# A change to a kernel

A Trainium2 kernel in raw Bass. Each change is traced through the code before it is run; then its result is given, and at the end why.

## The inputs

From the reference program:

~~~python
kernel_name = 'mk_gnn_ffn_d1_gnn_r8_402da1'
_drawn_inputs = setup_inputs
def setup_inputs(seed: int=0):
    np.random.seed(seed)
    _w = jnp.asarray
    def _rec_inputs():
        import jax
        import jax.numpy as jnp
        _gk = jax.random.key(seed)
        x = -0.0002117 + 1 * jax.random.normal(jax.random.fold_in(_gk, 1), (12500, 256), jnp.float32)
        src = jax.random.randint(jax.random.fold_in(_gk, 2), (200000,), 0, 12500, jnp.int32)
        dst = jnp.minimum((12500 * jax.random.uniform(jax.random.fold_in(_gk, 3), (200000,)) ** 2.0).astype(jnp.int32), 99999)
        _o = jnp.argsort(dst, stable=True)
        src = src[_o]
        dst = dst[_o]
        return (x, src, dst)
    x, src, dst = _rec_inputs()
    def _L0_gnn_setup():
        import jax, jax.numpy as jnp
        import numpy as np
        MEM_LEN = 12500
        Z_DIM = 256
        K = 7
        NUM_EDGES = 62500
        key = jax.random.key(seed)
        k1, k2, k3, k4, k5 = jax.random.split(key, 5)
        mems = jax.random.normal(k1, (MEM_LEN, Z_DIM), dtype=jnp.float32)
        r = jax.random.normal(k2, (1, Z_DIM), dtype=jnp.float32)
        W = jax.random.normal(k3, (Z_DIM, Z_DIM), dtype=jnp.float32) / np.sqrt(Z_DIM)
        y = jax.random.randint(k4, (1,), 0, MEM_LEN, dtype=jnp.int32)
        edge_index = jax.random.randint(k5, (2, NUM_EDGES), 0, MEM_LEN, dtype=jnp.int32)
        return {'mems': mems, 'r': r, 'W': W, 'y': y, 'edge_index': edge_index}
    _L0_gnn_all = _L0_gnn_setup()
    _L0_gnn_in = {k: v for k, v in _L0_gnn_all.items() if k in ('r', 'W', 'y')}
    del _L0_gnn_all
    def _L0_ffn_setup():
        import math
        import jax, jax.numpy as jnp
        import numpy as np
        CAPACITY_FACTOR = 1.25
        key = jax.random.key(seed)
        ks = jax.random.split(key, 5)
        B, L, D, F, E = (8, 1024, 256, 1024, 8)
        h = jax.random.normal(ks[0], (B, L, D), dtype=jnp.float32)
        gate_w = jax.random.normal(ks[1], (D, E), dtype=jnp.float32) * 0.02
        gate_b = jnp.zeros((E,), dtype=jnp.float32)
        w1 = jax.random.normal(ks[2], (E, D, F), dtype=jnp.float32) * (1.0 / math.sqrt(D))
        b1 = jnp.zeros((E, F), dtype=jnp.float32)
        w2 = jax.random.normal(ks[3], (E, F, D), dtype=jnp.float32) * (1.0 / math.sqrt(F))
        b2 = jnp.zeros((E, D), dtype=jnp.float32)
        return {'h': h, 'gate_w': gate_w, 'gate_b': gate_b, 'w1': w1, 'b1': b1, 'w2': w2, 'b2': b2}
    _L0_ffn_all = _L0_ffn_setup()
    _L0_ffn_in = {k: v for k, v in _L0_ffn_all.items() if k in ('gate_w', 'gate_b', 'w1', 'b1', 'w2', 'b2')}
    del _L0_ffn_all
    return {'x': x, 'src': src, 'dst': dst, 'L0_gnn_r': _L0_gnn_in['r'], 'L0_gnn_W': _L0_gnn_in['W'], 'L0_gnn_y': _L0_gnn_in['y'], 'L0_ffn_gate_w': _L0_ffn_in['gate_w'], 'L0_ffn_gate_b': _L0_ffn_in['gate_b'], 'L0_ffn_w1': _L0_ffn_in['w1'], 'L0_ffn_b1': _L0_ffn_in['b1'], 'L0_ffn_w2': _L0_ffn_in['w2'], 'L0_ffn_b2': _L0_ffn_in['b2']}
def setup_inputs(seed=0):
    import zlib
    import numpy as np
    out = dict(_drawn_inputs(seed))
    spreads = {'L0_ffn_gate_b': (0.0, 0.1), 'L0_ffn_b1': (0.0, 0.633), 'L0_ffn_b2': (0.0, 0.446)}
    factors = {'L0_gnn_r': 8.0}
    for name, (base, spread) in spreads.items():
        noise = np.random.default_rng([zlib.crc32(name.encode()), seed]).standard_normal(out[name].shape)
        drawn = base * np.exp(spread * noise) if base else spread * noise
        out[name] = jnp.asarray(drawn.astype(out[name].dtype))
    for name, factor in factors.items():
        out[name] = (out[name] * factor).astype(out[name].dtype)
    return out
~~~

## The kernel

This version passes the check below. Parts that the changes do not touch are left out, as marked.

~~~python
import concourse.bass as bass
from concourse import mybir
from contextlib import ExitStack
F32, I32, BF16 = mybir.dt.float32, mybir.dt.int32, mybir.dt.bfloat16
ALU = mybir.AluOpType
ACT = mybir.ActivationFunctionType
AX = mybir.AxisListType
P = 128
STOP_AT = None
def build(nc, x, src, dst, gnn_r, gnn_w, yidx, gate_w, gate_b, w1, b1, w2, b2, out, dbg=None):
    N, D = x.shape
    E = src.shape[0]
    KD = D // P
    NW = -(-N // P)
    LAST = N - (NW - 1) * P
# ... lines 16 to 22 left out
    FULL = E // P
    FB = FULL // P
    PAD_DST = 16384
    FAR = 1048576.0
# ... lines 27 to 30 left out
    ZC = 14
    NZC = NW // ZC
    U = ZC // 2
    NU = NW // U
    DVE_WIN = (NZC - 1) * U
    DVE_NORM = [i for i in range(ZC) if i % 3 == 1]
    ACT_NORM = [i for i in range(ZC) if i % 3 != 1]
    ACT_WIN = NW - DVE_WIN
    NE = gate_w.shape[1]
    F = w1.shape[2]
# ... lines 41 to 46 stand in the diff
    PC = 2 * NCH
    FB2 = FT // 2
    assert NCH % 2 == 0 and FB2 == 4 and KD == 2
    ARENA = 20096
    ctx = ExitStack()
    with ctx:
        def sb(name, shape, dt=F32):
            return ctx.enter_context(nc.sbuf_tensor(name, shape, dt))
        def sem(name):
            return ctx.enter_context(nc.semaphore(name))
        def dram(name, shape, dt=F32):
            return nc.dram_tensor(name, shape, dt, kind="Internal").ap()
        bank = [ctx.enter_context(nc.psum_tensor(f"bank{i}", [P, 512], F32)) for i in range(8)]
        up_bank = [bank[2], bank[3], bank[6], bank[7]]
        def turn_bank(j):
# ... lines 62 to 69 stand in the diff
        iota_b = sb("iota_b", [P, P], BF16)
        ident = sb("ident", [P, P])
        ones = sb("ones", [P, P])
# ... lines 73 to 79 stand in the diff
        win_i = sb("win_i", [P, NW], I32)
        win_f = sb("win_f", [P, NW])
        rep_rel = sb("rep_rel", [P, GT], BF16)
        r_rows = sb("r_rows", [P, D])
        y_i = sb("y_i", [P, 1], I32)
        y_f = sb("y_f", [P, 1])
        wy_i = sb("wy_i", [P, 1], I32)
# ... lines 87 to 89 left out
        arena = sb("arena", [P, ARENA])
        at = [0]
        def carve(shape, dt=F32):
            size = 1
            for n in shape:
                size *= n
            words = size if dt != BF16 else size // 2
            flat = arena[:, at[0]:at[0] + words]
            at[0] += words
            assert at[0] <= ARENA, (at[0], ARENA)
            if dt != F32:
                flat = flat.bitcast(dt)
            if len(shape) == 1:
                return flat
            names = "abcd"[:len(shape)]
            return flat.rearrange(f"p ({' '.join(names)}) -> p {' '.join(names)}", **dict(zip(names[1:], shape[1:])))
        gath = carve([GS, GT, D])
        at[0] = 0
# ... lines 108 to 112 left out
        at[0] = 0
# ... lines 114 to 116 left out
        at[0] = GS * GT * D
# ... lines 118 to 125 left out
        at[0] = here
        stage_f2 = carve([EB, P])
        at[0] = here
        near_row = carve([8 * P])[0:1, :]
        at[0] = here
        cross_row = carve([TILES])[0:1, :]
        at[0] = here
        sel = carve([2, GT, P])
        at[0] = here + (2 * 16 * (P + NW)) // 2
# ... lines 135 to 140 left out
        first_ring = carve([2, U], I32)
        at[0] = 0
        first_rows = carve([2, U, P])
        is_less = carve([U, P])
        diff = carve([2, U, KD, P])
        at[0] = here + GT * P * 2
        z_stat = carve([U, KD, P])
        z_back = carve([2, D])
        at[0] = here + (2 * 16 * (P + NW)) // 2
        grp_far = carve([GROUPS])
        at[0] = 0
        w1_sb = carve([2, KD, F])
        w2_sb = carve([2, FT, D])
        b2_rows = carve([NE, D])
        gnnw_sb = carve([KD, D])
        gatew_sb = carve([KD, NE])
        b1_cols = carve([NE * FT])
        turn = at[0]
        x_tile = carve([U, D])
        agg_stat = carve([U, KD, P])
        at[0] = turn
# ... lines 162 to 164 left out
        gate_l = carve([NW, NE])
        gate_e = carve([NW, NE])
        gate_t = carve([NW, NE])
# ... lines 168 to 193 stand in the diff
        grp_cmp = sb("grp_cmp", [1, GROUPS])
        base_i = sb("base_i", [1, GROUPS], I32)
        bad_sum = sb("bad_sum", [1, 1])
        bad_i = sb("bad_i", [1, 1], I32)
        mine_y = sb("mine_y", [P, 1])
        r_y = sb("r_y", [P, D])
# ... lines 200 to 235 left out
        place = sb("place", [P, NW])
        kept = sb("kept", [P, NW])
# ... lines 238 to 244 stand in the diff
        taken_f = sb("taken_f", [1, NE])
        taken_i = sb("taken_i", [1, NE + 1], I32)
        S = {}
        for name in ("""edges_cleared edges_in r_in y_in consts edges_float edge_psum edges_out lims limps lim_rows bases
                     cmp_ps hist_built hist_used hist_ps mean_sum square_ok ssum dst_rows_out last_built first_ok
# ... lines 250 to 261 stand in the diff
        gathered = [sem(f"gathered{i}") for i in range(GS)]
        def tally(name):
# ... lines 264 to 266 left out
        x_last = x[(NW - 1) * P:N, :].rearrange("p (k c) -> p k c", k=KD)
        z_win = z_table.rearrange("(w p) (k c) -> p k w c", p=P, k=KD)
        @block.sync
        def _(sp):
# ... lines 271 to 274 left out
            for i, e in enumerate((dst, src)):
                rows = FULL - FB * P
# ... lines 277 to 310 left out
            sp.dma_start(gateb_sb[:, :], gate_b.rearrange("(o e) -> o e", o=1).to_broadcast([P, NE])).then_inc(S["w_small"], 16)
            sp.dma_start(b1_rows[0:NE * FT, :], b1.rearrange("e (t c) -> (e t) c", c=P)).then_inc(S["w_small"], 16)
            sp.dma_start(b2_rows, b2.rearrange("(o e) d -> o e d", o=1).to_broadcast([P, NE, D])).then_inc(S["w_small"], 16)
# ... lines 314 to 317 left out
            with sp.Fori(1, NU - 1) as q:
                for j in range(U):
                    sp.wait_ge(S["x1_ok"], q * U + (j - U + 1))
                    load_x(q * U + j, j)
            for j in range(U):
                w = NW - U + j
                n = P if w < NW - 1 else LAST
                sp.wait_ge(S["x1_ok"], w - U + 1)
# ... lines 326 to 331 stand in the diff
                sp.dma_start(xs_rows[:, slot, 0:full, :],
                             xs[bass.ds(e * CAP + c0, full * P), :].rearrange("(t p) d -> p t d", p=P)).then_inc(S[f"xs_in{slot}"], 16)
                if n % P:
                    sp.dma_start(xs_rows[0:n % P, slot, full:full + 1, :],
                                 xs[bass.ds(e * CAP + (c0 + full * P), n % P), :].rearrange("(t p) d -> p t d", t=1)).then_inc(S[f"xs_in{slot}"], 16)
                else:
                    sp.sem_inc(S[f"xs_in{slot}"], 16)
            def load_or_skip(e, c, slot, took):
                with sp.If(took > CHUNKS[c][0]):
                    load_chunk(e, c, slot)
                with sp.Else():
                    sp.sem_inc(S[f"xs_in{slot}"], 32)
            def expert_pair(q, last):
                took = [sp.value_load(taken_i[0:1, bass.ds(q * 2 + i, 1)], min_val=0, max_val=N) for i in range(3)]
                for j in range(2):
# ... lines 347 to 401 stand in the diff
            nc.gpsimd.memset(stage_i[:, 1, FB:EB, :], 0).then_inc(S["edges_cleared"], 1)
            pool.wait_ge(S["edges_cleared"], 2)
            nc.gpsimd.memset(nodes[64:P, :, NW - 1, :], 0.0).then_inc(S["edges_cleared"], 1)
            pool.wait_ge(S["edges_cleared"], 3)
            nc.gpsimd.iota(iota_i[:, :], [[1, P]], base=0, channel_multiplier=0).then_inc(S["pool_ch"], 1)
            nc.gpsimd.iota(node_i[:, :], [[P, NW]], base=0, channel_multiplier=1).then_inc(S["pool_ch"], 1)
            nc.gpsimd.iota(win_i[:, :], [[P, NW]], base=0, channel_multiplier=0).then_inc(S["pool_ch"], 1)
            nc.gpsimd.memset(zeros[:, :], 0.0).then_inc(S["pool_ch"], 1)
            nc.gpsimd.memset(ones[:, :], 1.0).then_inc(S["pool_ch"], 1)
            nc.gpsimd.memset(neg_half[:, :], -0.5).then_inc(S["pool_ch"], 1)
            pool.wait_ge(S["pool_ch"], 6)
            pool.sem_inc(S["zeroed"], 1)
            nc.gpsimd.tensor_copy(iota_b[:, :], iota_i[:, :]).then_inc(S["consts"], 1)
            nc.gpsimd.tensor_copy(node_id[:, :], node_i[:, :]).then_inc(S["consts"], 1)
# ... lines 416 to 426 left out
                    pool.sem_inc(S["tick"], 1)
                nc.gpsimd.tensor_copy(first_ring[:, half, :], first_i[:, bass.ds(q * ZC + half * U, U)]).then_inc(S["first_idx"], 1)
                pool.wait_ge(S["first_idx"], q * 2 + (half + 1))
                pool.sem_inc(S["tick"], 1)
# ... lines 431 to 440 left out
            nc.gpsimd.tensor_tensor(rstd[:, :], var2[:, :], neg_half[:, :], ALU.pow).then_inc(S["pool_ch"], 1)
            pool.wait_ge(S["pool_ch"], 7)
            nc.gpsimd.tensor_tensor(rstd[:, :], rstd[:, :], not_y[:, :], ALU.mult).then_inc(S["pool_ch"], 1)
# ... lines 444 to 456 left out
            def gather_body(q, first):
                for half in range(2):
# ... lines 459 to 461 left out
                        pool.sem_inc(S["tick"], 1)
                    take_indices(q * 32 + half * 16, half)
                    pool.wait_ge(S["idx_ok"], q * 2 + half + 1)
                    pool.sem_inc(S["tick"], 1)
                    for s in range(4):
                        slot = half * 4 + s
                        if not first:
                            pool.wait_ge(S["agg_ps"], (q - 1) * 8 + slot + 1)
                            pool.sem_inc(S["tick"], 1)
# ... lines 471 to 480 left out
            with pool.If(n_bad > 0):
                pool.wait_ge(S["agg_ps"], GROUPS)
                with pool.Fori(0, GROUPS) as g:
                    pool.wait_ge(S["rep_free"], g + 1)
                    pool.sem_inc(S["tick"], 1)
                    nc.gpsimd.tensor_copy(idx_ring[:, 0, 0:GT], src_idx[:, bass.ds(g * GT, GT)]).then_inc(S["rep_idx"], 1)
                    pool.wait_ge(S["rep_idx"], g + 1)
                    pool.sem_inc(S["tick"], 1)
                    for t in range(GT):
                        nc.gpsimd.indirect_dma_start(
                            gath[:, 0, t, :], None, z_table,
                            bass.IndirectOffsetOnAxis(ap=idx_ring[:, 0, t:t + 1], axis=0)).then_inc(S["rep_got"], 16)
# ... lines 493 to 499 stand in the diff
                nc.gpsimd.tensor_copy(to[:, half, :], frm[:, bass.ds(q * ZC + half * HZ, HZ)]).then_inc(S[s_idx], 1)
                pool.wait_ge(S[s_idx], q * 2 + half + 1)
                pool.sem_inc(S["tick"], 1)
            def send(q, first):
                for half in range(2):
                    if not first:
                        pool.wait_ge(S[f"sent{half}"], q * (16 * HZ))
                        pool.sem_inc(S["tick"], 1)
                    index_half(send_idx, put_idx, q, half, "sidx")
# ... lines 509 to 548 stand in the diff
                return nodes[:, :, w, :]
            act.wait_ge(S["shift_ok"], 1)
            with act.Fori(0, ACT_WIN // 2) as q:
# ... lines 552 to 567 left out
            with act.Fori(1, NZC) as q:
                act.wait_ge(S["z_ok"], q + 1)
                act.sem_inc(S["tick"], 1)
                for i in range(ZC):
                    act.wait_ge(S["zT_ps"], q * ZC + (i - U + 1))
                    z_tile(q * ZC + i, i % U)
            act.wait_ge(S["zeroed"], 1)
# ... lines 575 to 584 stand in the diff
            for j in range(U):
                agg_tile(j, j)
            with act.Fori(1, NU) as q:
                for j in range(U):
                    act.wait_ge(S["conv_ps"], q * U + (j - U + 1))
                    agg_tile(q * U + j, j)
            act.wait_ge(S["lnb_ok"], 1)
            def norm_tile(to, w, sm):
                nc.scalar.activation(to, node_row(w), ACT.Identity, bias=shift2[:, bass.ds(w, 1)],
                                     scale=rstd2[:, bass.ds(w, 1)]).then_inc(S[sm], 1)
            for i in ACT_NORM:
                if i >= U:
                    act.wait_ge(S["hT_ps"], i - U + 1)
                    act.sem_inc(S["tick"], 1)
                norm_tile(h_tile[:, i % U, :, :], i, "h_ok")
            with act.Fori(1, NZC) as q:
                for i in ACT_NORM:
                    act.wait_ge(S["hT_ps"], q * ZC + (i - U + 1))
                    act.sem_inc(S["tick"], 1)
                    norm_tile(h_tile[:, i % U, :, :], q * ZC + i, "h_ok")
            act.wait_ge(S["gate_in"], 1)
# ... lines 606 to 612 stand in the diff
                for half in range(2):
                    act.wait_ge(S[f"sent{half}"], q * (16 * ZC // 2))
                    act.sem_inc(S["tick"], 1)
                    for s in range(half * ZC // 2, (half + 1) * ZC // 2):
                        send_tile(q * ZC + s, s)
            act.sem_inc(S["hid_ok"], FT)
            with act.Fori(0, NE // 2) as q:
                took = [act.value_load(taken_i[0:1, bass.ds(q * 2 + i, 1)], min_val=0, max_val=N) for i in range(2)]
                act.wait_ge(S["hid_ok"], q * (PC * FT) + FT)
                nc.scalar.activation(b1_pair, b1_cols[:, bass.ds(q * (2 * FT), 2 * FT)], ACT.Copy).then_inc(S["b1_now"], 1)
                act.wait_ge(S["b1_now"], q + 1)
                act.sem_inc(S["tick"], 1)
                for j in range(2):
                    for c in range(NCH):
                        n, s = CHUNKS[c][1], j * NCH + c
                        with act.If(took[j] > CHUNKS[c][0]):
                            act.wait_ge(S["l2_ps"], q * (2 * PC) + (2 * s + 2))
                            for f in range(FT):
                                act.wait_ge(S["l1_ps"], q * (PC * FB2) + ((s + 2) * FB2 + f // 2 + 1))
                                nc.scalar.activation(hid[:, f, 0:n], up_bank[f // 2][:, f % 2 * CR:f % 2 * CR + n], ACT.Relu,
                                                     bias=b1_pair[:, j * FT + f:j * FT + f + 1]).then_inc(S["hid_ok"], 1)
                        with act.Else():
                            act.wait_ge(S["hid_ok"], q * (PC * FT) + (s + 1) * FT)
                            act.sem_inc(S["hid_ok"], FT)
        @block.vector
        def _(dve):
            ch = [0]
            def then(ins):
                ch[0] += 1
                ins.then_inc(S["dve_ch"], 1)
                dve.wait_ge(S["dve_ch"], ch[0])
# ... lines 644 to 736 left out
            for b in range(NZC, 2 * NZC):
                count_first(b // 2, b % 2)
                if b > NZC:
                    dve.wait_ge(S["shift_ok"], 1)
                    wins = slice(ACT_WIN + (b - NZC - 1) * U, ACT_WIN + (b - NZC) * U)
                    for scale, op in ((rstd, ALU.mult), (shift, ALU.add)):
                        for k in range(KD):
                            ins = nc.vector.tensor_tensor(nodes[:, k, wins, :], nodes[:, k, wins, :],
# ... lines 745 to 808 left out
            for c in range(NZC):
                dve.wait_ge(S["diff_ok"], 2 * KD * (c + 1))
                for k in range(KD):
                    rows = nodes[:, k, c * ZC:(c + 1) * ZC, :]
                    ins = nc.vector.tensor_tensor(rows, rows, dinv[:, c * ZC:(c + 1) * ZC].unsqueeze(2).to_broadcast([P, ZC, P]),
# ... lines 814 to 879 left out
                dve.sem_inc(S["rep_bad"], 1)
                dve.wait_ge(S["rep_dst"], 1)
                nc.vector.tensor_scalar(grp_far, bank[4][:, 0:GROUPS], -FAR, FAR, ALU.mult, ALU.add).then_inc(S["rep_bad"], 1)
# ... lines 883 to 905 left out
            nc.vector.tensor_copy(b1_cols, bank[4][:, 0:NE * FT]).then_inc(S["b1_ok"], 1)
# ... lines 907 to 916 left out
                dve.sem_inc(S["tick"], 1)
# ... lines 918 to 931 left out
            nc.vector.scalar_tensor_tensor(var2[:, :], gap2[:, :], 0.25, var2[:, :], ALU.mult, ALU.add).then_inc(S["var_ok"], 1)
            dve.wait_ge(S["var_ok"], 2)
            then(nc.vector.scalar_tensor_tensor(shift2[:, :], mean2[:, :], -0.5, rstd2[:, :], ALU.mult, ALU.mult))
            dve.sem_inc(S["lnb_ok"], 1)
# ... lines 936 to 939 left out
                nc.vector.tensor_copy(h_feat[:, j, :, :], bank[turn_bank(j)][:, 0:D].rearrange("p (k c) -> p k c", k=KD)).then_inc(S["hT_ok"], 1)
# ... lines 941 to 972 left out
            dve.sem_inc(S["gate_in"], 1)
# ... lines 974 to 986 left out
            dve.sem_inc(S["pick_ok"], 1)
            dve.wait_ge(S["rank_ps"], 1)
            HW = NW // 2
            for i in range(2):
                rows = slice(i * HW, (i + 1) * HW)
# ... lines 992 to 998 left out
            for i in range(2):
                rows = slice(i * HW, (i + 1) * HW)
# ... lines 1001 to 1003 left out
            then(nc.vector.tensor_reduce(place[:, :], gate_l, AX.X, ALU.add))
            then(nc.vector.tensor_scalar(expert[:, :], expert[:, :], -1.0, float(NE), ALU.mult, ALU.add))
            then(nc.vector.tensor_scalar(norm[:, :], place[:, :], float(CAP), None, ALU.is_le))
            then(nc.vector.tensor_tensor(kept[:, :], kept[:, :], norm[:, :], ALU.mult))
            then(nc.vector.tensor_tensor(weight[:, :], best[:, :], kept[:, :], ALU.mult))
            then(nc.vector.tensor_scalar(place[:, :], place[:, :], float(CAP), -1.0, ALU.min, ALU.add))
# ... lines 1010 to 1020 stand in the diff
                    dve.wait_ge(S["xT_ps"], q * PC + (s + 2))
                    dve.wait_ge(S["l1_ps"], q * (PC * FB2) + (s + 1) * FB2)
                    nc.vector.tensor_copy(xs_feat[:, s % 2, :, 0:n],
                                          bank[s % 2].rearrange("p (k c) -> p k c", k=KD)[:, :, 0:n]).then_inc(S["xT_ok"], 1)
# ... lines 1025 to 1043 stand in the diff
            with dve.Fori(0, NE // 2) as q:
                took = [dve.value_load(taken_i[0:1, bass.ds(q * 2 + i, 1)], min_val=0, max_val=N) for i in range(3)]
# ... lines 1046 to 1101 stand in the diff
            for n, (i, b0, nb) in enumerate(EDGE_TURNS):
                pe.wait_ge(S["edges_float"], i + 1)
# ... lines 1104 to 1193 left out
                nc.tensor.matmul(bank[4][:, 0:GROUPS], ones[0:1, :], grp_bad[0:1, :], start=True, stop=True).then_inc(S["rep_dst"], 1)
                pe.sem_inc(S["rep_free"], 1)
                with pe.Fori(0, GROUPS) as g:
                    pe.wait_ge(S["rep_got"], g * (16 * GT) + 16 * GT)
                    pe.sem_inc(S["tick"], 1)
# ... lines 1199 to 1206 left out
                    pe.sem_inc(S["rep_free"], 1)
            pe.wait_ge(S["w_small"], 5 * 16)
            nc.tensor.transpose(bank[4][:, 0:NE * FT], b1_rows[0:NE * FT, :], ident[0:NE * FT, 0:NE * FT]).then_inc(S["b1_ps"], 1)
# ... lines 1210 to 1257 left out
            HW = NW // 2
            for i in range(2):
                rows = pick[:, i * HW:(i + 1) * HW, :].rearrange("p w e -> p (w e)")
# ... lines 1261 to 1273 left out
            def skip_turn(q, s):
                pe.wait_ge(S["xT_ps"], q * PC + (s + 1))
                pe.sem_inc(S["xT_ps"], 1)
            def up(q, s):
                j, n = s // NCH, CHUNKS[s % NCH][1]
                pe.wait_ge(S["xT_ok"], q * PC + (s + 3))
                if s % NCH == 0:
                    pe.wait_ge(S[f"w_in{j}"], q * 32 + 32)
                for b in range(FB2):
                    pe.wait_ge(S["hid_ok"], q * (PC * FT) + (s * FT + 2 * b + 2))
# ... lines 1284 to 1286 left out
                            last = nc.tensor.matmul(up_bank[b][:, i * CR:i * CR + n], w1_sb[:, j, k, f * P:(f + 1) * P],
                                                    xs_feat[:, s % 2, k, 0:n], start=(k == 0), stop=(k == KD - 1))
# ... lines 1289 to 1299 stand in the diff
            pe.wait_ge(S["routed"], 1)
            pe.sem_inc(S["xT_ps"], 1)
            pe.sem_inc(S["l1_ps"], 2 * FB2)
            pe.sem_inc(S["l2_ps"], 2)
            def turn_or_skip(q, s, took):
                with pe.If(took > CHUNKS[s % NCH][0]):
# ... lines 1306 to 1309 left out
            with pe.Fori(0, NE // 2) as q:
                took = [pe.value_load(taken_i[0:1, bass.ds(q * 2 + i, 1)], min_val=0, max_val=N) for i in range(3)]
                for s in range(PC):
                    inside = s % NCH < NCH - 1
                    with pe.If(took[s // NCH] > CHUNKS[s % NCH][0]):
                        up(q, s)
                        if inside:
                            turn_or_skip(q, s + 1, took[s // NCH])
                        down(q, s)
                    with pe.Else():
                        pe.wait_ge(S["l2_ps"], q * (2 * PC) + (2 * s + 2))
                        pe.sem_inc(S["l1_ps"], FB2)
                        pe.sem_inc(S["l2_ps"], 2)
                        if inside:
# ... lines 1324 to 1331 stand in the diff
    import numpy as np
    import concourse.bacc as bacc
# ... lines 1334 to 1344 left out
~~~

## The check

Each version is built for the chip and then run in the instruction-level simulator with its race detector on. The run must end, and the outputs must be finite and agree with the reference within bounds. A version can fail by a data race, a semaphore race, a deadlock, NaN or inf, wrong values, a read of memory that it has not written, or a refusal by the build. The simulator fills memory that was never written with NaN and refuses most reads of bytes that still belong to an earlier tile.

## Change 1, to the kernel above

~~~diff
--- before.py
+++ after.py
@@ -41,6 +41,8 @@
     FT = F // P
     CAP = max(1, -(-N * 5 // (4 * NE)))
     SLOTS = NE * CAP
+    XW = 2 * D + 2
+    TOK, GATE = 2 * D, 2 * D + 1
     CR = 2 * P
     NCH = -(-CAP // CR)
     CHUNKS = [(c, min(CR, CAP - c)) for c in range(0, CAP, CR)]
@@ -62,8 +64,7 @@
             return j if j < 6 else 2
         z_table = dram("z_table", [NW * P, D])
         dst_rows = dram("dst_rows", [EB * P, P])
-        xs = dram("xs", [SLOTS, D])
-        ys = dram("ys", [SLOTS, D])
+        xs = dram("xs", [SLOTS, XW])
         nodes = sb("nodes", [P, KD, NW, P])
         agg = nodes[:, :, :, :].rearrange("p k w c -> p k (w c)")
         iota_i = sb("iota_i", [P, P], I32)
@@ -73,7 +74,7 @@
         down_one = sb("down_one", [P, P])
         corner = sb("corner", [P, P])
         tri = sb("tri", [P, P])
-        zeros = sb("zeros", [P, D])
+        zeros = sb("zeros", [P, XW])
         neg_half = sb("neg_half", [P, NW])
         node_i = sb("node_i", [P, NW], I32)
         node_id = sb("node_id", [P, NW])
@@ -168,26 +169,21 @@
         pick = carve([NW, NE])
         b1_rows = carve([P])
         at[0] = turn
-        h_send = carve([ZC, D])
+        h_send = carve([ZC, XW])
         send_idx = carve([2, ZC // 2], I32)
         at[0] = turn
-        xs_rows = carve([2, 2, D])
+        xs_rows = carve([2, 2, XW])
         xs_feat = carve([2, KD, CR])
         hid = carve([FT, CR])
-        y_tile = carve([4, D])
+        y_row = carve([D])
+        y_low = carve([D])
+        y_high = carve([D])
+        y_fin = carve([D], I32)
+        o_tile = carve([4, D])
+        out_f = carve([4])
+        out_miss = carve([4])
+        out_idx = carve([4], I32)
         b1_pair = carve([2 * FT])
-        at[0] = turn
-        y_got = carve([ZC, D])
-        y_gated = carve([D])
-        y_clip = carve([D])
-        y_low = carve([D])
-        y_fin = carve([D], I32)
-        o_tile = carve([U, D])
-        row_sum = carve([NW])
-        odd = carve([NW])
-        odd_n = carve([1])
-        odd_i = carve([1], I32)
-        take_idx = carve([2, ZC // 2], I32)
         tile_lim = sb("tile_lim", [P, 2, EB])
         grp_base = sb("grp_base", [1, GROUPS])
         grp_bad = sb("grp_bad", [1, GROUPS])
@@ -238,7 +234,7 @@
         weight = sb("weight", [P, NW])
         slot_f = sb("slot_f", [P, NW])
         put_idx = sb("put_idx", [P, NW], I32)
-        get_idx = sb("get_idx", [P, NW], I32)
+        tok_id = sb("tok_id", [P, NW])
         rank_e = sb("rank_e", [P, NE])
         iota_f = sb("iota_f", [P, NE])
         gateb_sb = sb("gateb_sb", [P, NE])
@@ -250,12 +246,12 @@
                      first_idx first_in0 first_in1 first_used starts_ok starts_ps hist_start less_ok bn1_ok shift_ok
                      mem_ok mem_patched diff_ok dist_ok deg_ok z_ok tick near_ok near_ps chosen_ok zstat_ok zT_ps
                      agg_init selps idx_ok sel_ok agg_ps agg_added fixed xt_in2 xt_in3 xt_in4 xt_in5 xt_in6 out_done2
-                     out_done3 out_done4 out_done5 out_done6 zb_in0 zb_in1 zb_used odd_rows odd_ps odd_ok clean_ok
-                     clean_out clean_free clean_idx clean_got rep_idx rep_got rep_free rep_relok rep_sel rep_ps
-                     rep_added rep_bad rep_dst clean bn_ok zeroed rows_zero w_small w_in0 w_in1 xt_in0 xt_in1 aggst_ok
-                     conv_ps x1_ok var_ok lnb_ok h_ok h_dve hT_ps hT_ok logit_ps gate_taken gate_in gate_out pick_ok
-                     rank_ps routed send_h sidx sent0 sent1 xs_in0 xs_in1 xT_ps xT_ok l1_ps hid_ok l2_ps y_ok ys_out0
-                     ys_out1 ys_out2 ys_out3 b1_now tidx got0 got1 o_ok out_done0 out_done1 b1_ps b1_ok dve_ch pool_ch""").split():
+                     out_done3 out_done4 out_done5 out_done6 zb_in0 zb_in1 zb_used rep_idx rep_got rep_free rep_relok
+                     rep_sel rep_ps rep_added rep_bad rep_dst bn_ok zeroed rows_zero w_small w_in0 w_in1 xt_in0 xt_in1
+                     aggst_ok conv_ps x1_ok var_ok lnb_ok h_ok h_dve hT_ps hT_ok logit_ps gate_taken gate_in gate_out
+                     pick_ok rank_ps routed send_h send_x send_ids ids_ok res_ok row_step out_x1 sidx sent0 sent1
+                     xs_in0 xs_in1 xT_ps xT_ok l1_ps hid_ok l2_ps y_ok b1_now out_done0 out_done1 b1_ps b1_ok dve_ch
+                     pool_ch""").split():
             S[name] = sem(name)
         x_chunk = [sem(f"x_chunk{c}") for c in range(NZC)]
         table_out = [sem(f"table_out{c}") for c in range(NZC)]
@@ -326,6 +322,13 @@
                 sp.dma_start(x_tile[0:n, j, :], x[w * P:w * P + n, :]).then_inc(S[f"xt_in{j}"], 16)
             load_weights(0, 0)
             load_weights(1, 1)
+            for c in range(NZC):
+                a, b = c * ZC, min((c + 1) * ZC, NW - 1)
+                sp.wait_ge(S["x1_ok"], b + (c == NZC - 1))
+                for k in range(KD):
+                    sp.dma_start(out[0:(NW - 1) * P, :].rearrange("(w p) (k c) -> p k w c", p=P, k=KD)[:, k, a:b, :],
+                                 nodes[:, k, a:b, :]).then_inc(S["out_x1"], 16)
+            sp.dma_start(out[(NW - 1) * P:N, :].rearrange("p (k c) -> p k c", k=KD), nodes[0:LAST, :, NW - 1, :]).then_inc(S["out_x1"], 16)
             def load_chunk(e, c, slot):
                 c0, n = CHUNKS[c]
                 full = n // P
@@ -347,55 +350,23 @@
                     for c in range(NCH):
                         s = j * NCH + c
                         more = s + 2
-                        sp.wait_ge(S["xT_ps"], q * PC + (s + 2))
-                        sp.sem_inc(S["tick"], 1)
                         if not (last and more >= PC):
+                            sp.wait_ge(S["res_ok"], q * (2 * PC) + (2 * s + 4))
+                            sp.sem_inc(S["tick"], 1)
                             load_or_skip(q * 2 + more // NCH, more % NCH, s % 2, took[more // NCH])
-                        with sp.If(took[j] > CHUNKS[c][0]):
-                            for t in range(2):
-                                n, slot = min(P, CHUNKS[c][1] - t * P), s % 2 * 2 + t
-                                sp.wait_ge(S["y_ok"], q * (2 * PC) + (2 * s + t + 3))
-                                sp.dma_start(ys[bass.ds((q * 2 + j) * CAP + (CHUNKS[c][0] + t * P), n), :],
-                                             y_tile[0:n, slot, :]).then_inc(S[f"ys_out{slot}"], 16)
-                        with sp.Else():
-                            for slot in (s % 2 * 2, s % 2 * 2 + 1):
-                                sp.wait_ge(S[f"ys_out{slot}"], q * (16 * NCH) + (16 * (s // 2) + 16))
-                                sp.sem_inc(S[f"ys_out{slot}"], 16)
                     if not last:
                         sp.wait_ge(S["y_ok"], q * (2 * PC) + (2 * (j + 1) * NCH + 2))
                         load_weights(q * 2 + (j + 2), j)
-            sp.wait_ge(S["rows_zero"], 32 * (SLOTS // P + 1))
+            sp.wait_ge(S["rows_zero"], 16 * (SLOTS // P + 1))
             sp.wait_ge(S["sent0"], 16 * ZC // 2 * NZC)
             sp.wait_ge(S["sent1"], 16 * ZC // 2 * NZC)
-            for slot in range(4):
-                sp.sem_inc(S[f"ys_out{slot}"], 16)
             for c in range(2):
                 load_or_skip(0, c, c, sp.value_load(taken_i[0:1, 0:1], min_val=0, max_val=N))
             with sp.Fori(0, NE // 2 - 1) as q:
                 expert_pair(q, False)
             expert_pair(NE // 2 - 1, True)
-            with sp.Fori(0, NU - 1) as q:
-                for j in range(U):
-                    sp.wait_ge(S["o_ok"], q * U + j + 1)
-                    sp.dma_start(out[bass.ds((q * U + j) * P, P), :], o_tile[:, j, :]).then_inc(S[f"out_done{j}"], 16)
-            for j in range(U):
-                w = NW - U + j
-                n = P if w < NW - 1 else LAST
-                sp.wait_ge(S["o_ok"], w + 1)
-                sp.dma_start(out[w * P:w * P + n, :], o_tile[0:n, j, :]).then_inc(S[f"out_done{j}"], 16)
-            for j in range(U):
-                sp.wait_ge(S[f"out_done{j}"], 16 * NU)
-            sp.wait_ge(S["odd_ok"], 1)
-            n_odd = sp.value_load(odd_i[0:1, 0:1], min_val=0, max_val=P * NW)
-            with sp.If(n_odd > 0):
-                with sp.Fori(0, NW - 1) as w:
-                    sp.wait_ge(S["clean_ok"], w + 1)
-                    sp.dma_start(out[bass.ds(w * P, P), :], o_tile[:, 0, :]).then_inc(S["clean_out"], 16)
-                sp.wait_ge(S["clean_ok"], NW)
-                sp.dma_start(out[(NW - 1) * P:N, :], o_tile[0:LAST, 0, :]).then_inc(S["clean_out"], 16)
-                sp.wait_ge(S["clean_out"], 16 * NW + 16)
-            for t in range(4):
-                sp.wait_ge(S[f"ys_out{t}"], 16 * (NE * NCH // 2 + 1))
+            for slot in range(4):
+                sp.wait_ge(S[f"out_done{slot}"], 16 * (NE * NCH // 2 + 1))
         @block.gpsimd
         def _(pool):
             nc.gpsimd.memset(stage_i[:, 0, FB, :], PAD_DST).then_inc(S["edges_cleared"], 1)
@@ -493,7 +464,7 @@
             pool.wait_ge(S["var_ok"], 1)
             nc.gpsimd.tensor_tensor(rstd2[:, :], var2[:, :], neg_half[:, :], ALU.pow).then_inc(S["var_ok"], 1)
             pool.wait_ge(S["routed"], 1)
-            pool.wait_ge(S["rows_zero"], 32 * (SLOTS // P + 1))
+            pool.wait_ge(S["rows_zero"], 16 * (SLOTS // P + 1))
             last_row = pool.to_reg(SLOTS - 1)
             HZ = ZC // 2
             def index_half(to, frm, q, half, s_idx):
@@ -509,40 +480,37 @@
                     for s in range(HZ):
                         pool.wait_ge(S["send_h"], q * ZC + (half * HZ + s + 1))
                         pool.sem_inc(S["tick"], 1)
+                        if s == 0:
+                            pool.wait_ge(S["send_ids"], q * 2 + (half + 1))
+                            pool.sem_inc(S["tick"], 1)
+                        pool.wait_ge(S["send_x"], q * ZC + (half * HZ + s + 1))
+                        pool.sem_inc(S["tick"], 1)
                         nc.gpsimd.indirect_dma_start(
                             xs, bass.IndirectOffsetOnAxis(ap=send_idx[:, half, s:s + 1], axis=0), h_send[:, half * HZ + s, :], None,
                             bounds_check=last_row, oob_is_err=False).then_inc(S[f"sent{half}"], 16)
             send(0, True)
             with pool.Fori(1, NZC) as q:
                 send(q, False)
-            for t in range(4):
-                pool.wait_ge(S[f"ys_out{t}"], 16 * (NE * NCH // 2 + 1))
-            def fetch(q, first):
-                for half in range(2):
-                    if not first:
-                        pool.wait_ge(S["o_ok"], q * ZC + (half * HZ - HZ))
-                        pool.sem_inc(S["tick"], 1)
-                    index_half(take_idx, get_idx, q, half, "tidx")
-                    for s in range(HZ):
-                        nc.gpsimd.indirect_dma_start(
-                            y_got[:, half * HZ + s, :], None, ys,
-                            bass.IndirectOffsetOnAxis(ap=take_idx[:, half, s:s + 1], axis=0),
-                            bounds_check=last_row, oob_is_err=False).then_inc(S[f"got{half}"], 16)
-            fetch(0, True)
-            with pool.Fori(1, NZC) as q:
-                fetch(q, False)
-            pool.wait_ge(S["odd_ok"], 1)
-            n_odd = pool.value_load(odd_i[0:1, 0:1], min_val=0, max_val=P * NW)
-            with pool.If(n_odd > 0):
-                with pool.Fori(0, NW) as w:
-                    pool.wait_ge(S["clean_free"], w + 1)
-                    pool.sem_inc(S["tick"], 1)
-                    nc.gpsimd.tensor_copy(take_idx[:, 0, 0:1], get_idx[:, bass.ds(w, 1)]).then_inc(S["clean_idx"], 1)
-                    pool.wait_ge(S["clean_idx"], w + 1)
-                    pool.sem_inc(S["tick"], 1)
-                    nc.gpsimd.indirect_dma_start(
-                        y_got[:, 0, :], None, ys, bass.IndirectOffsetOnAxis(ap=take_idx[:, 0, 0:1], axis=0),
-                        bounds_check=last_row, oob_is_err=False).then_inc(S["clean_got"], 16)
+            pool.wait_ge(S["out_x1"], 16 * (KD * NZC + 1))
+            last_node = pool.to_reg(N - 1)
+            for slot in range(4):
+                pool.sem_inc(S[f"out_done{slot}"], 16)
+            with pool.Fori(0, NE // 2) as q:
+                took = [pool.value_load(taken_i[0:1, bass.ds(q * 2 + i, 1)], min_val=0, max_val=N) for i in range(2)]
+                for s in range(PC):
+                    with pool.If(took[s // NCH] > CHUNKS[s % NCH][0]):
+                        for t in range(2):
+                            n, slot = min(P, CHUNKS[s % NCH][1] - t * P), s % 2 * 2 + t
+                            pool.wait_ge(S["res_ok"], q * (2 * PC) + (2 * s + t + 3))
+                            pool.sem_inc(S["tick"], 1)
+                            nc.gpsimd.indirect_dma_start(
+                                out, bass.IndirectOffsetOnAxis(ap=out_idx[0:n, slot:slot + 1], axis=0), o_tile[0:n, slot, :], None,
+                                bounds_check=last_node, oob_is_err=False).then_inc(S[f"out_done{slot}"], 16)
+                    with pool.Else():
+                        for t in range(2):
+                            slot = s % 2 * 2 + t
+                            pool.wait_ge(S[f"out_done{slot}"], q * (16 * NCH) + (16 * (s // 2) + 16))
+                            pool.sem_inc(S[f"out_done{slot}"], 16)
         @block.scalar
         def _(act):
             def node_row(w):
@@ -575,10 +543,8 @@
             ROW_WIN = SLOTS // P
             with act.Fori(0, ROW_WIN) as i:
                 act.wait_ge(S["agg_ps"], i * (GROUPS // ROW_WIN) + 1)
-                for rows in (xs, ys):
-                    act.dma_start(rows[bass.ds(i * P, P), :], zeros[:, :]).then_inc(S["rows_zero"], 16)
-            for rows in (xs, ys):
-                act.dma_start(rows[ROW_WIN * P:SLOTS, :], zeros[0:SLOTS - ROW_WIN * P, :]).then_inc(S["rows_zero"], 16)
+                act.dma_start(xs[bass.ds(i * P, P), :], zeros[:, :]).then_inc(S["rows_zero"], 16)
+            act.dma_start(xs[ROW_WIN * P:SLOTS, :], zeros[0:SLOTS - ROW_WIN * P, :]).then_inc(S["rows_zero"], 16)
             act.wait_ge(S["fixed"], 1)
             def agg_tile(w, j):
                 nc.scalar.activation(agg_stat[:, j, :, :], node_row(w), ACT.Copy).then_inc(S["aggst_ok"], 1)
@@ -606,7 +572,7 @@
             nc.scalar.activation(gate_e, gate_l, ACT.Exp).then_inc(S["gate_out"], 1)
             act.wait_ge(S["routed"], 1)
             def send_tile(w, s):
-                norm_tile(h_send[:, s, :].rearrange("p (k c) -> p k c", k=KD), w, "send_h")
+                norm_tile(h_send[:, s, 0:D].rearrange("p (k c) -> p k c", k=KD), w, "send_h")
             for s in range(ZC):
                 send_tile(s, s)
             with act.Fori(1, NZC) as q:
@@ -1010,11 +976,26 @@
             then(nc.vector.scalar_tensor_tensor(slot_f[:, :], expert[:, :], float(CAP), place[:, :], ALU.mult, ALU.add))
             then(nc.vector.tensor_scalar(norm[:, :], node_id[:, :], float(N), FAR, ALU.is_ge, ALU.mult))
             then(nc.vector.tensor_tensor(slot_f[:, :], slot_f[:, :], norm[:, :], ALU.add))
-            then(nc.vector.tensor_copy(get_idx[:, :], slot_f[:, :]))
+            then(nc.vector.tensor_scalar(tok_id[:, :], node_id[:, :], 1.0, None, ALU.add))
             then(nc.vector.tensor_scalar(kept[:, :], kept[:, :], -FAR, FAR, ALU.mult, ALU.add))
             then(nc.vector.tensor_tensor(slot_f[:, :], slot_f[:, :], kept[:, :], ALU.add))
             then(nc.vector.tensor_copy(put_idx[:, :], slot_f[:, :]))
             dve.sem_inc(S["routed"], 1)
+            def send_parts(q, first):
+                for half in range(2):
+                    if not first:
+                        dve.wait_ge(S[f"sent{half}"], q * (16 * U))
+                    rows, wins = slice(half * U, (half + 1) * U), bass.ds(q * ZC + half * U, U)
+                    nc.vector.tensor_copy(h_send[:, rows, TOK], tok_id[:, wins]).then_inc(S["ids_ok"], 1)
+                    nc.vector.tensor_copy(h_send[:, rows, GATE], weight[:, wins]).then_inc(S["ids_ok"], 1)
+                    dve.wait_ge(S["ids_ok"], q * 4 + 2 * (half + 1))
+                    dve.sem_inc(S["send_ids"], 1)
+                    for s in range(half * U, (half + 1) * U):
+                        nc.vector.tensor_copy(h_send[:, s, D:2 * D].rearrange("p (k c) -> p k c", k=KD),
+                                              nodes[:, :, q * ZC + s, :]).then_inc(S["send_x"], 1)
+            send_parts(0, True)
+            with dve.Fori(1, NZC) as q:
+                send_parts(q, False)
             def feats(q, s, took):
                 n = CHUNKS[s % NCH][1]
                 with dve.If(took > CHUNKS[s % NCH][0]):
@@ -1025,19 +1006,48 @@
                 with dve.Else():
                     dve.wait_ge(S["xT_ok"], q * PC + (s + 2))
                     dve.sem_inc(S["xT_ok"], 1)
+            BIG = 3.4028234e38
+            STEPS_ROW = 10
             def results(q, s, took):
                 j, c = s // NCH, s % NCH
                 with dve.If(took > CHUNKS[c][0]):
                     for t in range(2):
                         n, slot = min(P, CHUNKS[c][1] - t * P), s % 2 * 2 + t
-                        dve.wait_ge(S[f"ys_out{slot}"], q * (16 * NCH) + (16 * (s // 2) + 16))
+                        token = xs_rows[0:n, s % 2, t, :]
+                        at_step = [0]
+                        def step(ins):
+                            at_step[0] += 1
+                            ins.then_inc(S["row_step"], 1)
+                        def done():
+                            dve.wait_ge(S["row_step"], q * (2 * PC * STEPS_ROW) + ((2 * s + t) * STEPS_ROW + at_step[0]))
                         dve.wait_ge(S["l2_ps"], q * (2 * PC) + (2 * s + t + 3))
-                        nc.vector.tensor_tensor(y_tile[0:n, slot, :], bank[4 + t][0:n, 0:D],
+                        nc.vector.tensor_tensor(y_row[0:n, :], bank[4 + t][0:n, 0:D],
                                                 b2_rows[0:n, bass.ds(q * 2 + j, 1), :].rearrange("p o d -> p (o d)"),
                                                 ALU.add).then_inc(S["y_ok"], 1)
+                        dve.wait_ge(S["y_ok"], q * (2 * PC) + (2 * s + t + 3))
+                        step(nc.vector.tensor_scalar(y_row[0:n, :], y_row[0:n, :], token[:, GATE:GATE + 1], None, ALU.mult))
+                        dve.wait_ge(S[f"out_done{slot}"], q * (16 * NCH) + (16 * (s // 2) + 16))
+                        step(nc.vector.tensor_scalar(out_miss[0:n, slot:slot + 1], token[:, TOK:TOK + 1], 0.0, FAR, ALU.is_equal, ALU.mult))
+                        step(nc.vector.tensor_scalar(out_f[0:n, slot:slot + 1], token[:, TOK:TOK + 1], -1.0, None, ALU.add))
+                        done()
+                        step(nc.vector.tensor_tensor(out_f[0:n, slot:slot + 1], out_f[0:n, slot:slot + 1], out_miss[0:n, slot:slot + 1], ALU.add))
+                        step(nc.vector.tensor_scalar(y_low[0:n, :], y_row[0:n, :], -BIG, -1.0e4, ALU.is_lt, ALU.mult))
+                        step(nc.vector.tensor_scalar(y_high[0:n, :], y_row[0:n, :], BIG, 1.0e4, ALU.is_gt, ALU.mult))
+                        step(nc.vector.tensor_scalar(y_fin[0:n, :], y_row[0:n, :], 0.0, 0.0, ALU.mult, ALU.is_equal))
+                        done()
+                        step(nc.vector.tensor_copy(out_idx[0:n, slot:slot + 1], out_f[0:n, slot:slot + 1]))
+                        step(nc.vector.tensor_tensor(y_high[0:n, :], y_high[0:n, :], y_low[0:n, :], ALU.add))
+                        done()
+                        dve.sem_inc(S["tick"], 1)
+                        step(nc.vector.copy_predicated(y_high[0:n, :], y_fin[0:n, :], y_row[0:n, :]))
+                        done()
+                        nc.vector.tensor_tensor(o_tile[0:n, slot, :], token[:, D:2 * D], y_high[0:n, :], ALU.add).then_inc(S["res_ok"], 1)
                 with dve.Else():
-                    dve.wait_ge(S["y_ok"], q * (2 * PC) + (2 * s + 2))
+                    dve.wait_ge(S["res_ok"], q * (2 * PC) + (2 * s + 2))
+                    dve.sem_inc(S["row_step"], 2 * STEPS_ROW)
                     dve.sem_inc(S["y_ok"], 2)
+                    dve.sem_inc(S["res_ok"], 2)
+            dve.sem_inc(S["res_ok"], 2)
             dve.sem_inc(S["xT_ok"], 2)
             dve.sem_inc(S["y_ok"], 2)
             feats(0, 0, dve.value_load(taken_i[0:1, 0:1], min_val=0, max_val=N))
@@ -1046,56 +1056,6 @@
                 for s in range(PC):
                     feats(q, s + 1, took[(s + 1) // NCH])
                     results(q, s, took[s // NCH])
-            def finish(q, s, first):
-                w, j = q * ZC + s, s % U
-                half_of = s // U
-                if s % U == 0:
-                    dve.wait_ge(S[f"got{half_of}"], q * (16 * U) + 16 * U)
-                    dve.sem_inc(S["tick"], 1)
-                if not (first and s < U):
-                    dve.wait_ge(S[f"out_done{j}"], q * 32 + 16 * half_of)
-                nc.vector.scalar_tensor_tensor(o_tile[:, j, :].rearrange("p (k c) -> p k c", k=KD),
-                                               y_got[:, s, :].rearrange("p (k c) -> p k c", k=KD), weight[:, bass.ds(w, 1)],
-                                               nodes[:, :, w, :], ALU.mult, ALU.add,
-                                               accum_out=row_sum[:, bass.ds(w, 1)]).then_inc(S["o_ok"], 1)
-            for s in range(ZC):
-                finish(0, s, True)
-            with dve.Fori(1, NZC) as q:
-                for s in range(ZC):
-                    finish(q, s, False)
-            dve.wait_ge(S["o_ok"], NW)
-            then(nc.vector.tensor_scalar(odd, row_sum, 0.0, 0.0, ALU.mult, ALU.is_equal))
-            then(nc.vector.tensor_scalar(odd, odd, -1.0, 1.0, ALU.mult, ALU.add))
-            then(nc.vector.tensor_reduce(odd_n, odd, AX.X, ALU.add))
-            dve.sem_inc(S["odd_rows"], 1)
-            dve.wait_ge(S["odd_ps"], 1)
-            then(nc.vector.tensor_copy(odd_i, bank[0][:, 0:1]))
-            dve.sem_inc(S["odd_ok"], 1)
-            BIG = 3.4028234e38
-            n_odd = dve.value_load(odd_i[0:1, 0:1], min_val=0, max_val=P * NW)
-            with dve.If(n_odd > 0):
-                dve.sem_inc(S["clean_free"], 1)
-                dve.sem_inc(S["clean_out"], 16)
-                dve.wait_ge(S["out_done0"], 16 * NU)
-                with dve.Fori(0, NW) as w:
-                    dve.wait_ge(S["clean_got"], w * 16 + 16)
-                    dve.sem_inc(S["tick"], 1)
-                    nc.vector.tensor_scalar(y_gated, y_got[:, 0, :], weight[:, bass.ds(w, 1)], None, ALU.mult).then_inc(S["clean"], 1)
-                    dve.wait_ge(S["clean"], w * 6 + 1)
-                    dve.sem_inc(S["clean_free"], 1)
-                    nc.vector.tensor_scalar(y_low, y_gated, -BIG, -1.0e4, ALU.is_lt, ALU.mult).then_inc(S["clean"], 1)
-                    nc.vector.tensor_scalar(y_clip, y_gated, BIG, 1.0e4, ALU.is_gt, ALU.mult).then_inc(S["clean"], 1)
-                    nc.vector.tensor_scalar(y_fin, y_gated, 0.0, 0.0, ALU.mult, ALU.is_equal).then_inc(S["clean"], 1)
-                    dve.wait_ge(S["clean"], w * 6 + 4)
-                    nc.vector.tensor_tensor(y_clip, y_clip, y_low, ALU.add).then_inc(S["clean"], 1)
-                    dve.wait_ge(S["clean"], w * 6 + 5)
-                    dve.sem_inc(S["tick"], 1)
-                    nc.vector.copy_predicated(y_clip, y_fin, y_gated).then_inc(S["clean"], 1)
-                    dve.wait_ge(S["clean"], w * 6 + 6)
-                    dve.wait_ge(S["clean_out"], w * 16 + 16)
-                    nc.vector.tensor_tensor(o_tile[:, 0, :].rearrange("p (k c) -> p k c", k=KD), nodes[:, :, w, :],
-                                            y_clip.rearrange("p (k c) -> p k c", k=KD), ALU.add).then_inc(S["clean_ok"], 1)
-                    dve.wait_ge(S["clean_ok"], w + 1)
         @block.tensor
         def _(pe):
             pe.wait_ge(S["consts"], 7)
@@ -1289,11 +1249,12 @@
                     last.then_inc(S["l1_ps"], 1)
             def down(q, s):
                 j, n = s // NCH, CHUNKS[s % NCH][1]
-                pe.wait_ge(S["hid_ok"], q * (PC * FT) + (s + 2) * FT)
                 for t in range(2):
                     m = min(P, n - t * P)
                     pe.wait_ge(S["y_ok"], q * (2 * PC) + (2 * s + t + 1))
                     for f in range(FT):
+                        if t == 0 and f % 2 == 0:
+                            pe.wait_ge(S["hid_ok"], q * (PC * FT) + ((s + 1) * FT + f + 2))
                         last = nc.tensor.matmul(bank[4 + t][0:m, 0:D], hid[:, f, t * P:t * P + m], w2_sb[:, j, f, :],
                                                 start=(f == 0), stop=(f == FT - 1))
                     last.then_inc(S["l2_ps"], 1)
@@ -1324,8 +1285,6 @@
                             skip_turn(q, s + 1)
                     if not inside:
                         turn_or_skip(q, s + 1, took[(s + 1) // NCH])
-            pe.wait_ge(S["odd_rows"], 1)
-            nc.tensor.matmul(bank[0][:, 0:1], ones[:, :], odd_n, start=True, stop=True).then_inc(S["odd_ps"], 1)
 _INS = ["x", "src", "dst", "L0_gnn_r", "L0_gnn_W", "L0_gnn_y", "L0_ffn_gate_w", "L0_ffn_gate_b",
         "L0_ffn_w1", "L0_ffn_b1", "L0_ffn_w2", "L0_ffn_b2"]
 def kernel(**inputs):
~~~

### Trace

1. The diff in order.
- Constants: XW = 514, TOK = 512, GATE = 513.
- DRAM: `xs` becomes [15632, 514] and `ys` goes. `zeros` becomes [128, 514].
- Arena from `turn`: `h_send` [14, 514], `xs_rows` [2, 2, 514], `y_row`, `y_low`, `y_high`, `y_fin`, `o_tile`, `out_f`, `out_miss`, `out_idx` and `b1_pair` are laid out anew.
- `get_idx` becomes `tok_id`, and the semaphore list changes.
- SP copies `nodes` to `out`, and chunk loads wait on `res_ok`.
- Pool: sends wait on `send_ids` and `send_x`; rows are scattered into `out`; the fetch and clean code goes.
- ACT zeroes only `xs` and normalises into columns 0:256 of `h_send`.
- DVE gains `send_parts` and a new `results`; `finish` and the clean loop go.
- PE waits on `hid_ok` per pair of f; the `odd` matmul goes.

2. Numbers. N = 12500 gives NW = 98 and LAST = 84. CAP = 1954, SLOTS = 15632, and NCH = 8 with a last chunk of 162 rows (128 + 34). PC = 16, FT = 8, U = 7, NZC = 7.

3. Does the arena still fit? `turn` = 4096 + 4096 + 2048 + 512 + 16 + 64 = 10832 words. The send view is 14*514 = 7196 words plus 14 for `send_idx`, so it ends at 18042. The expert view ends at turn + 7204 = 18036. ARENA is 20096, so the assert holds. `zeros` grows by 1032 bytes, which is small.

4. Copy of x1 to `out`. The first trip waits for `x1_ok` 14 and copies windows 0..13. The last has a = 84, b = 97 and waits for 98, then the 84-row tail follows. That is 2*7 + 1 = 15 DMAs, and Pool waits for `16 * (KD * NZC + 1)` = 240. Every scatter into `out` follows that wait, so the copy cannot land over a result.

5. Zeroing. `ROW_WIN` = 122, with a remainder of 16 rows, makes 123 DMAs of 16. Both waiters use `16 * (SLOTS // P + 1)` = 1968, which matches. A row never sent has token word 0. Then `out_miss` = 1048576, and the index lies beyond N - 1 and is dropped by the bounds check.

6. Step counts in `results`. The steps are gate multiply, miss, minus one, add, low, high, fin, index copy, add and predicated copy: 10 = STEPS_ROW. The skip path adds 20 to `row_step`, 2 to `y_ok` and 2 to `res_ok`. For s = 0, t = 0 the wait on `y_ok` is 3, and the seed of 2 plus one add gives 3. Counts agree.

7. Loads against readers. Chunk s+2 waits for `res_ok` 2s+4, which is the seed 2 plus both tiles of chunk s. The final `tensor_tensor` reading `token[:, D:2 * D]` raises it, so `xs_rows` is free by then. The scatter waits for 2s+t+3 and `o_tile` reuse waits on `out_done`, seeded 16: chunk s = 2 asks 32, the seed plus one scatter. This holds.

8. PE `down`. For s = 0, f = 0 the wait is FT + 2 = 10, the ACT seed 8 plus two tiles; f = 6 asks 16. All eight `hid` tiles are covered before tile t = 1 reads them.

9. Send order on DVE. In trip 0 half 0, `ids_ok` reaches 2 and `send_ids` 1; Pool asks 1. In trip 6 half 1, `ids_ok` reaches 28 and Pool asks 14. The rewrites of `h_send` wait for `sent{half}` at q*112, the full count of the earlier trips. Nothing is missing inside this loop.

10. The two views from `turn` now need comparison, since they share bytes. Expert view in words from `turn`: `xs_rows` 0..2055, `xs_feat` to 3079, `hid` to 5127, `y_row` to 5383, `y_low` to 5639, `y_high` to 5895, `y_fin` to 6151, `o_tile` to 7175, three blocks of four to 7187, `b1_pair` 7188..7203. Send view: `h_send` row 13 is 6682..7195 and `send_idx` is 7196..7209. So `b1_pair` covers columns 506..513 of row 13, among them its token and gate words, and the first 8 of the 14 index words.

11. Do the other expert buffers get protection? SP waits for `sent0` and `sent1` at 784 before loading `xs_rows`. `xs_feat` follows `xT_ps` of a loaded chunk, `hid` follows `l1_ps`, and the DVE row buffers follow `l2_ps` of a chunk that has been loaded. All of these sit behind the sends.

12. Is `b1_pair` behind them too? On ACT, after the send loop, come `act.sem_inc(S["hid_ok"], FT)`, then a `value_load` of `taken_i`, then `act.wait_ge(S["hid_ok"], q * (PC * FT) + FT)`, which at q = 0 asks for 8. ACT has just added those 8 itself, so the wait passes at once. Then `nc.scalar.activation(b1_pair, b1_cols[...], ACT.Copy)` writes.

13. What has ACT learned about the sends by then? Its last trip, q = 6, waits for `sent0` and `sent1` at 6*112 = 672, which is the end of trip 5 only. The sends of trip 6 bring each to 784, and ACT never waits for 784. For row 13 of trip 6, Pool must still wait for `send_h` 98, which is raised by ACT's own last `norm_tile`, and only then start the DMA that reads row 13 and `send_idx`. ACT's next engine write is `b1_pair`.

14. Could the value load or `routed` order it? `taken_i` belongs to routing, which precedes the sends, and `routed` was met before trip 0. `b1_now` comes after the write. The DVE writes of columns 512 and 513 for trip 6, and Pool's `tensor_copy` into `send_idx`, are likewise never awaited by ACT. The path stays open.

15. Was this overlap present earlier? The old send view ended at 3584 + 14 = 3598, while the old `b1_pair` started at 1024 + 1024 + 2048 + 1024 = 5120. The regions were apart, so no wait was needed then. The wider rows bring them together.

16. Weighing. The ACT write of `b1_pair` has no order against the last indirect DMA's reads of `h_send` row 13 and `send_idx`. A lost index or token could also spoil values, but the unordered access comes first and is there on every schedule. No deadlock or build refusal was found in the printed lines. The transposes of `xs_rows` are left out and carry no weight here. The forecast is a data race at the first `b1_pair` write.

Verdict before the run: it fails with a data race (chance of passing: 5 in 100).

### Result

The version failed with a data race.

~~~text
RaceCondition: Single-core race (core 0)
WRITE(arena) without proper synchronization with prior op READ(arena) that updates sent0 to 688, but this WRITE only waited on sent0 >= 672.
Prior Instruction I-1545 :  PL DMACopy out=[dt.float32@xs_set:[[514, 15632], [1, 514]]] in=[dt.float32@arena_set+10832:[[20096, 128], [1, 514]], dt.int32@arena_set+18028:[[20096, 128], [1, 1]], R[Pool_val_15631_1433]] queue=qPoolDynamic mode=Copy oob_is_err=False cce_op=AluOpType.bypass single_packet=False ant_dge_precooked=False  update:S[sent0]+=16
Current Instruction I-2928 : ACT Activation out=[dt.float32@arena_set+18020:[[20096, 128], [1, 16]]] in=[dt.float32@arena_set:R[Activation_tmp_2926][[20096, 128], [1, 16]], 0, 1, 0] func=ActivationFunctionType.Copy  update:S[b1_now]++1
~~~

## Trying a fix

Steps 10 to 13 found it. I-1545 is trip 6's first indirect send, reading `send_idx` at 18028 and ending at `sent0` 688. I-2928 writes `b1_pair` at 18020..18035 after ACT's last wait, 672. ACT needs both semaphores at 784.

~~~diff
--- before.py
+++ after.py
@@ -582,4 +582,6 @@
                     for s in range(half * ZC // 2, (half + 1) * ZC // 2):
                         send_tile(q * ZC + s, s)
+            act.wait_ge(S["sent0"], 16 * ZC // 2 * NZC)
+            act.wait_ge(S["sent1"], 16 * ZC // 2 * NZC)
             act.sem_inc(S["hid_ok"], FT)
             with act.Fori(0, NE // 2) as q:
~~~

Both waits ask for 784, the full count of seven trips of seven sends per half, so no read of `h_send` or `send_idx` remains when `b1_pair` is written. The sends need only `send_h` 98, DVE's parts and earlier zeroing, so no cycle forms. No space or count changes. The remaining risk is a second fault in the scatter, the DVE row steps or the left-out transposes. Chance of passing: 83 in 100.

The patched version stopped with an error in the simulator.

~~~text
RuntimeError: Attempt to update semaphore #216 out_done0 in software dma but it must start at 0 and instead its value is 16
~~~

### A second try, on top of the first

The first fault is gone: the race on `b1_pair` no longer shows, and another refusal that it hid does. The simulator names `out_done0`, which Pool's indirect scatter is the first DMA to raise. The change seeds each `out_done` with `pool.sem_inc(..., 16)` just before the loop, so the value is 16 where 0 is required. The old `ys_out` semaphores were seeded too, but SP's DMAs raised them. The page DMA: Bandwidth & Descriptors of the Trainium skill also asks for 0 at first DMA use. The seed has to go, with 16 taken from DVE's and Pool's waits and SP's last one. The `pool.sem_inc` for a skipped chunk also raises `out_done` without a DMA, and has to go too. A small Pool DMA into a row of its own keeps that count.

~~~diff
--- before.py
+++ after.py
@@ -66,4 +66,5 @@
         dst_rows = dram("dst_rows", [EB * P, P])
         xs = dram("xs", [SLOTS, XW])
+        skip_rows = dram("skip_rows", [4, D])
         nodes = sb("nodes", [P, KD, NW, P])
         agg = nodes[:, :, :, :].rearrange("p k w c -> p k (w c)")
@@ -367,5 +368,5 @@
             expert_pair(NE // 2 - 1, True)
             for slot in range(4):
-                sp.wait_ge(S[f"out_done{slot}"], 16 * (NE * NCH // 2 + 1))
+                sp.wait_ge(S[f"out_done{slot}"], 16 * (NE * NCH // 2))
         @block.gpsimd
         def _(pool):
@@ -494,6 +495,4 @@
             pool.wait_ge(S["out_x1"], 16 * (KD * NZC + 1))
             last_node = pool.to_reg(N - 1)
-            for slot in range(4):
-                pool.sem_inc(S[f"out_done{slot}"], 16)
             with pool.Fori(0, NE // 2) as q:
                 took = [pool.value_load(taken_i[0:1, bass.ds(q * 2 + i, 1)], min_val=0, max_val=N) for i in range(2)]
@@ -510,6 +509,6 @@
                         for t in range(2):
                             slot = s % 2 * 2 + t
-                            pool.wait_ge(S[f"out_done{slot}"], q * (16 * NCH) + (16 * (s // 2) + 16))
-                            pool.sem_inc(S[f"out_done{slot}"], 16)
+                            pool.wait_ge(S[f"out_done{slot}"], q * (16 * NCH) + 16 * (s // 2))
+                            nc.gpsimd.dma_start(skip_rows[slot:slot + 1, :], zeros[0:1, 0:D]).then_inc(S[f"out_done{slot}"], 16)
         @block.scalar
         def _(act):
@@ -1029,5 +1028,5 @@
                         dve.wait_ge(S["y_ok"], q * (2 * PC) + (2 * s + t + 3))
                         step(nc.vector.tensor_scalar(y_row[0:n, :], y_row[0:n, :], token[:, GATE:GATE + 1], None, ALU.mult))
-                        dve.wait_ge(S[f"out_done{slot}"], q * (16 * NCH) + (16 * (s // 2) + 16))
+                        dve.wait_ge(S[f"out_done{slot}"], q * (16 * NCH) + 16 * (s // 2))
                         step(nc.vector.tensor_scalar(out_miss[0:n, slot:slot + 1], token[:, TOK:TOK + 1], 0.0, FAR, ALU.is_equal, ALU.mult))
                         step(nc.vector.tensor_scalar(out_f[0:n, slot:slot + 1], token[:, TOK:TOK + 1], -1.0, None, ALU.add))
~~~

Only Pool DMAs now raise `out_done`, from 0 to 32 * 16 = 512 per slot, which is what SP awaits. DVE asks 0 for the first use of a slot and 16 for the second. A skip's DMA follows every earlier count of its slot and writes its own row, so it races with nothing. The remaining risk is a refusal of the small DMA, or a fault in the row steps that the earlier stop hid. Chance of passing: 77 in 100.

The patched version passed the check.

The last run confirms that no race on `b1_pair` and no refusal of `out_done0` remains; the patched version was not run on a chip. The patch cures both. It gives up any overlap of the last sends with the `b1_pair` write. The DMA into `skip_rows` was not tested alone. Placing `b1_pair` past `send_idx` would also part the two. "ACT's last wait, 672": that is its last on `sent0`; the one on `hid_ok` follows.

## Why change 1 failed

The deciding rule comes from the first message: a write must be ordered after an earlier DMA's read of the same bytes, which here needs the count that the read raises. Before the change the send view ended at word 3598 and `b1_pair` began at 5120, counted from `turn`, so separate addresses protected it.

The second rule comes from the simulator: a semaphore raised by a software DMA must stand at 0 when the first such DMA raises it.

A chip would be exposed to the race too: the Trainium skill's architecture page calls unsynchronised access to the same memory by independent engines a real hazard. Actual corruption was not run.

The trace in hindsight. Steps 10 to 13 decided it and hold. Step 13 follows the last row, while the reported pair is the first send's index word, which step 10 had included. Step 7 counts `out_done` rightly from its seed, but the first try's run refused that seed, so its "This holds" did not stand, and a second fault lay behind the race. The patched version passed with the left-out transposes in place.

To carry over. When a row width grows inside an arena whose views share one base, recompute each buffer's word range in every view. For each new overlap, check that the later writer is ordered after the final count of the earlier DMAs, by its own wait or through another engine's, and not only after the count of the last loop wait. Where a Pool DMA raises a semaphore, check also that the semaphore stands at 0 at the first such DMA.
